# A change to a kernel

A Trainium2 kernel in raw Bass. Each change is traced through the code before it is run; then its result is given, and at the end why.

## The inputs

From the reference program:

~~~python
kernel_name = 'mk_perceiver_d2_seqx_r4_1e10bf'
~~~

The reference program's inputs, by name, type and shape:

~~~text
x: float32 [8, 64, 256]
ctx_1024: float32 [8, 1601, 256]
L0_xattn_Wq: float32 [256, 256]
L0_xattn_Wk: float32 [256, 256]
L0_xattn_Wv: float32 [256, 256]
L0_xattn_Wo: float32 [256, 256]
L0_attn_Wq: float32 [256, 256]
L0_attn_Wk: float32 [256, 256]
L0_attn_Wv: float32 [256, 256]
L0_attn_Wo: float32 [256, 256]
L0_attn_bo: float32 [256]
L0_ffn_Wg: float32 [256, 256]
L0_ffn_bg: float32 [256]
L0_ffn_We: float32 [8, 256, 256]
L0_ffn_be: float32 [8, 256]
L1_xattn_Wq: float32 [256, 256]
L1_xattn_bq: float32 [256]
L1_xattn_Wk: float32 [256, 256]
L1_xattn_bk: float32 [256]
L1_xattn_Wv: float32 [256, 256]
L1_xattn_bv: float32 [256]
L1_xattn_Wo: float32 [256, 256]
L1_xattn_bo: float32 [256]
L1_attn_A: float32 [64, 64]
L1_attn_B: float32 [64, 256]
L1_attn_C: float32 [256, 64]
L1_attn_gamma: float32 [256]
L1_attn_beta: float32 [256]
L1_ffn_router_gate: float32 [8, 256]
L1_ffn_w_gate: float32 [8, 1024, 256]
L1_ffn_router_up: float32 [8, 256]
L1_ffn_w_up: float32 [8, 1024, 256]
L1_ffn_router_down: float32 [8, 1024]
L1_ffn_w_down: float32 [8, 256, 1024]
~~~

## The kernel

This version passes the check below. Parts that the changes do not touch are left out, as marked.

~~~python
from contextlib import ExitStack
import concourse.bass as bass
import numpy as np
from concourse import mybir
F32 = mybir.dt.float32
F16 = mybir.dt.float16
U32 = mybir.dt.uint32
ALU = mybir.AluOpType
ACT = mybir.ActivationFunctionType
AX = mybir.AxisListType
P = 128
D = 256
KC = D // P
B = 8
G = 2 * B
NQ = 64
T = B * NQ
TT = T // P
H = 16
DH = D // H
NP = H // 2
S = 1601
KT = -(-S // P)
HALF = (S + 1) // 2
E = 8
FI = 1024
# ... lines 27 to 33 stand in the diff
M_SCALE = 64.0
LN_EPS = 1e-5
F32_MAX = 3.4028234663852886e38
CLAMP = 1e6
HALVES = [(0, HALF), (HALF, S - HALF)]
TILE_ROWS = [min(P, S - P * k) for k in range(KT)]
QUARTERS = [(0, HALF - HALF // 2), (HALF - HALF // 2, HALF // 2), (HALF, HALF // 2), (HALF + HALF // 2, HALF // 2)]
QW = QUARTERS[0][1]
V_TILES = [range(2 * v, min(2 * v + 2, KT)) for v in range((KT + 1) // 2)]
K_UNITS, V_UNITS = 8, len(V_TILES)
PROLOGUE_UNITS = ("Q K0 K1 P0 P1 K2 P2 K3 P3 V0 P4 P5 K4 P6 P7 K5 P8 K6 P9 V1 P10 K7 P11 N0 P12 N1 P13 N2 P14 P15 "
                  "T N3").split()
# ... lines 46 to 64 left out
PRING = 4
# ... lines 66 to 79 left out
def events(g, k):
    at = KT * g + k
# ... lines 82 to 127 left out
def users_before():
    before, last = {}, {3: ("q32_done", 1)}
    for name in PROLOGUE_UNITS:
        if name == "Q":
            continue
        r, at = (1 if name[0] == "N" else 0), place(name, True)
        before[name, r] = last.get(at)
        last[at] = read_by(name, r)
    before["q_turn", 0, 0], before["q_make", 0, 0] = None, event_read_by("q_turn", 0, 0)
    for g in range(G):
        for k in range(KT):
            for name in STEP_UNITS[k]:
                if name in ("S", "W") or not has_unit(name, g):
                    continue
                r, at = round_of(name, g), 3 if name == "O" else place(name, False)
                before[name, r] = last.get(at)
                last[at] = read_by(name, r)
# ... lines 145 to 149 left out
    last[3] = read_by("O", G - 1)
    for event in LAST:
        if event_read_by(*event):
            before[event] = last[3]
            last[3] = event_read_by(*event)
# ... lines 155 to 161 stand in the diff
    return max([m for m in range(n) if ctx_slot(m) == ctx_slot(n)], default=None)
def ctx_loads(n):
    return sum(ctx_slot(m) == ctx_slot(n) for m in range(n + 1))
def build(nc, d, out):
    with ExitStack() as ctx:
        def sb(stack, name, shape, dt=F32):
            return stack.enter_context(nc.sbuf_tensor(name, shape, dt))
        sems = {}
        def sem(name):
            if name not in sems:
                sems[name] = ctx.enter_context(nc.semaphore(name))
            return sems[name]
        def need(eng, name, value):
            if value > 0:
                eng.wait_ge(sem(name), value)
# ... lines 177 to 186 left out
        small = sb(ctx, "small", [P, 24])
# ... lines 188 to 197 left out
        topi = sb(ctx, "topi", [P, 3 * TT, 8], U32)
        topf = sb(ctx, "topf", [P, 3 * TT, 2])
        pr = sb(ctx, "pr", [P, 3 * TT, 2])
# ... lines 201 to 207 stand in the diff
        ones16 = sb(ctx, "ones16", [P, P], F16)
        xn = sb(ctx, "xn", [P, D])
        xnT = sb(ctx, "xnT", [P, KC, P])
        xh = sb(ctx, "xh", [P, KC, P], F16)
        xl = sb(ctx, "xl", [P, KC, P], F16)
# ... lines 213 to 226 left out
        with ExitStack() as s:
            st_s = sb(s, "st_s", [N, 2, NQ])
# ... lines 229 to 232 left out
            g_f = sb(s, "g_f", [P, D], U32)
        with ExitStack() as s:
            stage0 = sb(s, "stage0", [P, KC * 2 * D])
# ... lines 236 to 243 stand in the diff
        a_w = sb(ctx, "a_w", [P, D])
        a_wT = sb(ctx, "a_wT", [P, KC, P])
        a_z = sb(ctx, "a_z", [P, D])
# ... lines 247 to 268 left out
        ks = [sb(ctx, "ks0", [P, NP, S], F16)]
        with ExitStack() as s:
# ... lines 271 to 273 left out
            ih = sb(s, "ih", [P, IT, T], F16)
            il = sb(s, "il", [P, IT, T], F16)
            i32 = sb(s, "i32", [P, 2, T])
            sg = sb(s, "sg", [P, 3, T])
            ldT = sb(s, "ldT", [E, T])
        ks.append(sb(ctx, "ks1", [P, NP, S], F16))
        c32 = [c32a[:, 0, :], c32a[:, 1, :], c32b[:, 0, :], c32b[:, 1, :]]
        ch = [sb(ctx, f"ch{i}", [P, KC, S], F16) for i in range(2)]
        cl = [sb(ctx, f"cl{i}", [P, KC, S], F16) for i in range(2)]
        kh = sb(ctx, "kh", [P, 2, S], F16)
        kl = sb(ctx, "kl", [P, 2, S], F16)
# ... lines 285 to 292 stand in the diff
        rinv = sb(ctx, "rinv", [P, GROUPS, NQ])
        osum = sb(ctx, "osum", [P, GROUPS, NQ])
        ps = ctx.enter_context(nc.psum_tensor("ps", [P, 8, BANK], F32))
        flat = ps[:, :, :].rearrange("p b c -> p (b c)")
        slot = [flat[:, 2048:2560], flat[:, 2560:3072], flat[:, 3072:4096], flat[:, 1024:2048]]
        mid = ps[:, 3, :]
        pvb = ps[:, 2, 0:GROUPS * NQ].rearrange("p (g q) -> p g q", g=GROUPS)
        block = ctx.enter_context(nc.Block())
        def heads_by_dim(q):
            return q.rearrange("p (a c) -> p c a", a=H).unsqueeze(3).broadcast_to([P, DH, H, 4])
        @block.sync
        def _(sp):
            def load(dst, src, name):
                sp.dma_start(dst, src).then_inc(sem(name), 16)
            def load_ctx(n):
                b, (k0, w), kc = n // 4, HALVES[n % 4 // 2], n % 2
                if ctx_last(n) is not None:
                    sp.wait_ge(sem("clo_done"), ctx_last(n) + 1)
                load(c32[ctx_slot(n)][:, 0:w], d["ctxT"][b, :, kc, k0:k0 + w], f"ctx_in{ctx_slot(n)}")
            def load_stage(z):
                need(sp, "stage_lo", z - 1)
                if z < 2:
                    src = d["wkv"][z].rearrange("p k w c -> p (k w c)")
                elif z < 6:
                    src = d["fw"][:, (z - 2) // 2, 1024 * (z % 2):1024 * (z % 2) + 1024]
                if z < 6:
                    load(stage[z % 2][:, :], src, f"stage_in{z % 2}")
                else:
                    row = d["fb"][:, 1024 * (z % 2):1024 * (z % 2) + 1024]
                    load(stage[z % 2][64:65, :], row, f"stage_in{z % 2}")
                    load(stage[z % 2][96:97, :], row, f"stage_in{z % 2}")
            def restack(r, mt):
# ... lines 325 to 352 stand in the diff
                    load(d["cparts"][b, part], c[b % 2][:, :, :], f"parts_stored{b % 2}")
            def load_parts(r, h):
                u, b, (k0, w) = r % 2, r - B, HALVES[h]
                sp.wait_ge(sem(f"parts_stored{b % 2}"), 32 * (b // 2 + 1))
                sp.wait_ge(sem(f"parts_stored{u}"), 32 * (B // 2))
                sp.wait_ge(sem("v_mm"), V_UNITS * (r - 2) + (4 if h == 0 else V_UNITS))
                need(sp, f"parts_in{h}", 32 * b)
                for part, c in enumerate((ch, cl)):
                    load(c[u][:, :, k0:k0 + w], d["cparts"][b, part, :, :, k0:k0 + w], f"parts_in{h}")
            def event(name, layer, t):
                if name == "q_store":
                    store_queries(layer, t)
                elif name == "a_v":
                    sp.wait_ge(sem("a_v"), t + 1)
                    for n in range(2):
                        load(d["scratch"][2 * t + n].rearrange("h s c -> s h c"),
                             a_v[NQ * n:NQ * n + NQ, :].rearrange("s (h c) -> s h c", h=H), "scratch_out")
                elif name == "a_qk":
                    sp.wait_ge(sem("scratch_out"), 32 * (t + 1))
                    load(a_w[:, :], d["scratch"].rearrange("b h (q s) c -> (b h q) (s c)", q=4)[P * t:P * t + P, :],
                         "a_w_in")
            load(x[:, :, :], d["x"], "x_in")
# ... lines 375 to 382 stand in the diff
            load_high_queries(1)
            load_queries(1)
            restack(0, 1)
# ... lines 386 to 389 left out
            sp.wait_ge(sem("clo_done"), 8)
            load_stage(1)
            load_stage(2)
            load(wg[:, :, :], d["wg"], "wg_in")
            for g in range(G):
                for k in range(KT):
# ... lines 396 to 415 left out
                    if (g, k) == (2, 0):
                        sp.wait_ge(sem("stage_lo"), STAGE_JOBS)
                        load(aw[:, :, :, :], d["aw"], "aw_in")
                        sp.wait_ge(sem("q_mm"), TT)
                        load(wq[:, :, :], d["wq"][1], "wq1_in")
                    if (g, k) == (B, 8):
                        sp.wait_ge(sem("xo_mm"), TT)
                        load(wo[:, :, :], d["wo"][1], "wo1_in")
                    if (g, k) == (B + 3, 0):
                        sp.wait_ge(sem("f_m"), TT)
                        load(rows[:, 0:2, :], d["rows"][:, 4:6, :], "gamma_in")
                    if (g, k) == (G - 1, 1):
                        sp.wait_ge(sem("main_mm"), 2 * KT * (G - 1))
                        for w in range(3):
                            load(w32[:, w, :], d["wgu"][w], f"w_in{w}")
            for w in range(3, 2 * IT):
                sp.wait_ge(sem("wlo_done"), w - 2)
                load(w32[:, w % 3, :], d["wgu"][w], f"w_in{w % 3}")
            for e in range(E):
                w = 2 * IT + e
                sp.wait_ge(sem("wlo_done"), w - 2)
                load(w32[:, w % 3, :], d["wd"][e], f"w_in{w % 3}")
            sp.wait_ge(sem("x_final"), 1)
            load(out, x[:, :, :], "out_done")
            sp.wait_ge(sem("out_done"), 16)
        @block.gpsimd
        def _(pool):
            def load(dst, src, name):
                pool.dma_start(dst, src).then_inc(sem(name), 16)
# ... lines 445 to 447 left out
            def klo(r, ku):
                mt, (k0, w) = ku // 4, QUARTERS[ku % 4]
                pool.wait_ge(sem("khi_done"), K_UNITS * r + ku + 1)
                nc.gpsimd.tensor_tensor(kl[:, mt, k0:k0 + w], k32[:, ku % 2, 0:w], kh[:, mt, k0:k0 + w],
                                        ALU.subtract).then_inc(sem("klo_done"), 1)
            def event(name, layer, t):
                if name == "q_stats":
                    inverse_root(t)
                elif name in ("out", "a_x", "f_end", "g_stats", "m_stats"):
                    to = {"out": "s_" if layer else "a_", "a_x": "f_", "f_end": "q_", "g_stats": "g_",
# ... lines 458 to 463 stand in the diff
            load(sel[:, :], d["sel"], "const_in")
            load(wo[:, :, :], d["wo"][0], "wo0_in")
            load(am[:, 0, :, :], d["am"], "am_in")
            load(bT[:, :, :], d["bT"], "ssm_in")
            load(cT[:, :], d["cT"], "ssm_in")
            load(rw[:, :, :, :], d["rw"], "rw_in")
            load(rdw[:, :, :], d["rdw"], "rw_in")
            pool.wait_ge(sem("half_ready"), 1)
            inverse_root(0)
            nc.gpsimd.memset(v[:, :, :, DH:VW], 1.0).then_inc(sem("v_ones"), 1)
# ... lines 474 to 491 left out
        def _(pe):
            def mm(o, lhsT, rhs, start, stop, shared=False):
                return nc.tensor.matmul(o, lhsT, rhs, start=start, stop=stop, skip_group_check=shared)
# ... lines 495 to 497 left out
            def input_ready(r, h):
                if r < B:
                    pe.wait_ge(sem("clo_done"), 4 * r + 2 * h + 2)
                else:
                    for h_ in range(h + 1):
                        pe.wait_ge(sem(f"parts_in{h_}"), 32 * (r - B + 1))
# ... lines 504 to 513 left out
            def v_unit(r, vu, o):
                layer, u = r // B, r % 2
                input_ready(r, int(P * (V_TILES[vu][-1] + 1) > HALF))
                for i, kt in enumerate(V_TILES[vu]):
                    n = TILE_ROWS[kt]
                    for kc in range(KC):
                        for m, (c, w) in enumerate(((ch, wvh), (ch, wvl), (cl, wvh))):
                            last = mm(o[0:n, D * i:D * i + D], c[u][:, kc, P * kt:P * kt + n], w[layer][:, kc, :],
                                      kc == 0 and m == 0, kc == KC - 1 and m == 2)
                last.then_inc(sem("v_mm"), 1)
            def p_unit(r, i, o):
                j0, quarter = pairs_and_quarter(i)
                k0, w = QUARTERS[quarter]
                mt = j0 // 4
                if i == 0 and r == 0:
                    pe.wait_ge(sem("qbcur_first"), 1)
                elif i == 0:
# ... lines 531 to 538 stand in the diff
                    pe.wait_ge(sem("const_ready"), 1)
                pe.wait_ge(sem("m_ready"), r + 1)
                for j in range(NP):
                    last = mm(o[0:1, P * j:P * j + P], m16[:, j:j + 1], ident16[:, :], True, True)
                last.then_inc(sem("t_mm"), 1)
            def o_unit(r):
                pe.wait_ge(sem("o_copied"), r + 1)
                mm(mid[:, 0:GROUPS * NQ], sel[:, :], osum[:, :, :].rearrange("p g q -> p (g q)"), True,
                   True).then_inc(sem("o_mm"), 1)
            def run_unit(name, r, prologue=False):
# ... lines 549 to 557 left out
                elif letter == "T":
                    t_unit(r, o)
                else:
                    o_unit(r)
# ... lines 562 to 578 stand in the diff
                    need(pe, "o_copied", g)
                if k % 2 == 0:
                    pe.wait_ge(sem("v_done"), V_UNITS * g + k // 2 + 1)
                pe.wait_ge(sem("exp_done"), 2 * KT * g + 2 * k + 2)
# ... lines 583 to 589 stand in the diff
                for kc in range(KC):
                    last = mm(o, lhsT[kc], rhs[kc], kc == 0, kc == KC - 1)
                return last
            def event(name, layer, t):
# ... lines 594 to 597 left out
                if name.endswith("_turn"):
                    pe.wait_ge(sem("xn_ready"), turn_index(name, layer, t) + 1)
                    src = xm[:, t, :] if name[0] == "m" else xn[:, :]
# ... lines 601 to 603 left out
                elif name == "out":
                    if t == 0:
                        pe.wait_ge(sem(f"wo{layer}_in"), 16)
                    pe.wait_ge(sem("oT_done"), 2 * (B * layer + 2 * t + 2))
# ... lines 608 to 616 left out
                elif name == "power":
# ... lines 618 to 622 left out
                    mm(mid[0:N, N:2 * N], am[:, t, 0, :], am[:, t, 1, :], True, True).then_inc(sem("am_mm"), 1)
# ... lines 624 to 645 left out
                elif name == "a_x":
                    mm(mid[:, D:2 * D], a_m[:, :], a_z[:, :], True, True).then_inc(sem("a_x_mm"), 1)
# ... lines 648 to 683 left out
            pe.wait_ge(sem("ones_in"), 32)
# ... lines 685 to 764 left out
        def _(act):
            def split_stage(z):
                act.wait_ge(sem(f"stage_in{z % 2}"), 16 * (z // 2 + 1) if z < 6 else 16 * 5)
                s = stage[z % 2]
                if z < 2:
                    w = s[:, :].rearrange("p (k w c) -> p k w c", k=KC, w=2)
                    nc.scalar.activation(wkh[z][:, :, :], w[:, :, 0, :], ACT.Copy, scale=W_SCALE)
                    ins = nc.scalar.activation(wvh[z][:, :, :], w[:, :, 1, :], ACT.Copy, scale=W_SCALE)
                elif z < 6:
                    ins = nc.scalar.activation(fwh[:, (z - 2) // 2, 1024 * (z % 2):1024 * (z % 2) + 1024], s[:, :],
                                               ACT.Copy, scale=W_SCALE)
                else:
                    act.wait_ge(sem("fb_clear"), 1)
                    for r in (slice(64, 65), slice(96, 97)):
                        ins = nc.scalar.activation(fb[r, 1024 * (z % 2):1024 * (z % 2) + 1024], s[r, :], ACT.Copy,
                                                   scale=W_SCALE)
                ins.then_inc(sem("stage_hi"), 1)
            def split_ctx(n):
                g, i, s = n // 4, n % 4, ctx_slot(n)
                h, kc, u = i // 2, i % 2, g % 2
                k0, w = HALVES[h]
# ... lines 786 to 788 left out
                nc.scalar.activation(ch[u][:, kc, k0:k0 + w], c32[s][:, 0:w], ACT.Copy).then_inc(sem("chi_done"), 1)
            def after_unit(name, r, prologue=False):
                letter, i, layer = name[0], int(name[1:] or 0), r // B
                o = None if letter == "O" else slot[place(name, prologue)]
                if letter in "KN":
# ... lines 794 to 799 left out
                    if layer:
                        func, how["bias"] = ACT.Identity, bias[:, 1, mt:mt + 1]
                    nc.scalar.activation(k32[:, i % 2, 0:w], o[:, 0:w], func, **how).then_inc(sem("k32_done"), 1)
                    nc.scalar.activation(kh[:, mt, k0:k0 + w], o[:, 0:w], func, **how).then_inc(sem("khi_done"), 1)
                elif letter == "V" and layer == 0:
# ... lines 805 to 807 left out
                    need(act, "pv_mm", KT * (r - 1) + kts[-1] + 1)
                    nc.scalar.activation(v[0:n, kts[0]:kts[-1] + 1, :, 0:DH],
                                         o[0:n, 0:D * len(kts)].rearrange("p (k h d) -> p k h d", h=H, d=DH),
                                         ACT.Copy, scale=1 / W_SCALE).then_inc(sem("v_done"), 1)
# ... lines 812 to 826 stand in the diff
                if w == 2 * IT or w == 2 * IT + 1:
                    act.wait_ge(sem("gu_mm"), w - 1)
                elif w > 2 * IT:
# ... lines 830 to 832 left out
                nc.scalar.activation(wh[:, w % 2, :], w32[:, w % 3, :], ACT.Copy, scale=W_SCALE)\
                   .then_inc(sem("whi_done"), 1)
            def event(name, layer, t):
                if name.endswith("_turn"):
# ... lines 837 to 840 left out
                    if name == "f_turn":
                        act.wait_ge(sem("xnT_ready"), m + 1)
                        nc.scalar.activation(xh[:, :, :], xnT[:, :, :], ACT.Copy).then_inc(sem("xh_ready"), 1)
                elif name == "q_make":
# ... lines 845 to 847 left out
                    for mt in range(2):
                        o = mid[:, P * mt:P * mt + P]
                        if layer:
                            ins = nc.scalar.activation(q32[:, mt, :], o, ACT.Identity, bias=bias[:, 0, mt:mt + 1])
                        else:
                            ins = nc.scalar.activation(q32[:, mt, :], o, ACT.Copy)
                    ins.then_inc(sem("q32_done"), 1)
                elif name == "stage":
                    split_stage(t)
                elif name == "power":
                    act.wait_ge(sem("am_mm"), t + 1)
                    nc.scalar.activation(am[:, t + 1, :, :], mid[0:N, 0:2 * N].rearrange("p (w c) -> p w c", w=2),
# ... lines 860 to 866 stand in the diff
                elif name == "a_e":
                    act.wait_ge(sem("a_max"), t + 1)
                    nc.scalar.activation(a_e[:, :], mid[:, 0:H], ACT.Exp, scale=DH ** -0.5, bias=a_s[:, 1:2],
                                         accum_out=a_s[:, 2:3]).then_inc(sem("a_exp"), 1)
                elif name == "a_w":
                    act.wait_ge(sem("a_w_mm"), t + 1)
                    nc.scalar.activation(a_wT[:, :, :], mid[:, 0:D].rearrange("p (k c) -> p k c", k=KC), ACT.Copy)
                    nc.scalar.activation(a_m[:, :], mid[:, D:D + P], ACT.Copy).then_inc(sem("a_wT"), 1)
# ... lines 875 to 878 left out
                elif name[:2] == "f_" and name[2:].isdigit():
# ... lines 880 to 882 left out
                    for n in range(2):
                        q = 8 * t + 2 * i + n
                        need(act, "f_add", q - 3)
                        nc.scalar.activation(f_y[:, q % 4, :], mid[:, D * n:D * n + D], ACT.Relu,
                                             scale=f_w[:, 2 * i + n:2 * i + n + 1]).then_inc(sem("f_r"), 1)
# ... lines 888 to 928 left out
            def inner(it):
# ... lines 930 to 934 left out
                nc.scalar.activation(ih[:, it, :], i32[:, it % 2, :], ACT.Copy).then_inc(sem("ihi_done"), 1)
            def scale_tokens(i):
                r, e = i // E, i % E
                for t in range(TT):
                    ins = nc.scalar.activation(xc[:, 1, t, :], xm[:, t, :], ACT.Copy,
                                               scale=cmb[:, TT * r + t, e:e + 1])
                ins.then_inc(sem("xc_ready1"), 1)
# ... lines 942 to 959 left out
            nc.scalar.activation(ldT[:, :], ps[0:E, 4, :], ACT.Copy).then_inc(sem("ldT_ready"), 1)
# ... lines 961 to 966 left out
        def _(dve):
            chained = [0]
            def link(ins):
                chained[0] += 1
                ins.then_inc(sem("dve_chain"), 1)
# ... lines 972 to 979 left out
            def split_stage(z):
                dve.wait_ge(sem("stage_hi"), z + 1)
                s = stage[z % 2]
                if z < 2:
                    w = s[:, :].rearrange("p (k w c) -> p k w c", k=KC, w=2)
                    for n, (hi, lo) in enumerate(((wkh, wkl), (wvh, wvl))):
                        ins = nc.vector.scalar_tensor_tensor(lo[z][:, :, :], w[:, :, n, :], W_SCALE, hi[z][:, :, :],
                                                             ALU.mult, ALU.subtract)
                else:
# ... lines 989 to 993 left out
                    ins = nc.vector.scalar_tensor_tensor(lo, s, W_SCALE, hi, ALU.mult, ALU.subtract)
                ins.then_inc(sem("stage_lo"), 1)
            def split_ctx(n):
                g, i, s = n // 4, n % 4, ctx_slot(n)
                h, kc, u = i // 2, i % 2, g % 2
                k0, w = HALVES[h]
# ... lines 1000 to 1002 left out
            def after_unit(name, r, prologue=False):
                letter, i, layer = name[0], int(name[1:] or 0), r // B
                o = None if letter == "O" else slot[place(name, prologue)]
                if letter == "V" and layer == 1:
# ... lines 1007 to 1009 left out
                    need(dve, "pv_mm", KT * (r - 1) + kts[-1] + 1)
                    nc.vector.scalar_tensor_tensor(
                        v[0:n, kts[0]:kts[-1] + 1, :, 0:DH],
                        o[0:n, 0:D * len(kts)].rearrange("p (k h d) -> p k h d", h=H, d=DH), 1 / W_SCALE,
                        rows[0:n, 3, :].rearrange("p (h d) -> p h d", h=H).unsqueeze(1)
                        .broadcast_to([n, len(kts), H, DH]), ALU.mult, ALU.add).then_inc(sem("v_done"), 1)
                elif letter == "O":
                    divide(r, 0)
                elif letter == "P":
                    j0, quarter = pairs_and_quarter(i)
                    w = QUARTERS[quarter][1]
# ... lines 1021 to 1027 stand in the diff
                    dve.wait_ge(sem("max_done"), 2 * NP * (r + 1))
                    need(dve, "m_ready", r)
                    nc.vector.reduce_max(m32[:, :], mpart[:, :, :], AX.X).then_inc(sem("m32_done"), 1)
                    dve.wait_ge(sem("m32_done"), r + 1)
                    need(dve, "t_mm", r)
                    nc.vector.tensor_scalar(m16[:, :], m32[:, :], 1 / M_SCALE, None, ALU.mult)\
                      .then_inc(sem("m_ready"), 1)
            def divide(r, half):
                two = slice(2 * half, 2 * half + 2)
                dve.wait_ge(sem("o_mm"), r + 1)
                need(dve, "xo_mm", r // 2)
                nc.vector.reciprocal(rinv[:, two, :], mid[:, 2 * NQ * half:2 * NQ * half + 2 * NQ]
                                     .rearrange("p (g q) -> p g q", g=2)).then_inc(sem(f"o_inverse{half}"), 1)
                dve.wait_ge(sem(f"o_inverse{half}"), r + 1)
                nc.vector.tensor_tensor(oT[:, two, NQ * (r % 2):NQ * (r % 2) + NQ], osum[:, two, :],
                                        rinv[:, two, :], ALU.mult).then_inc(sem("oT_done"), 1)
            def take_sums(r):
                dve.wait_ge(sem("pv_mm"), KT * (r + 1))
                need(dve, "oT_done", 2 * r)
                nc.vector.tensor_copy(osum[:, :, :], pvb).then_inc(sem("o_copied"), 1)
            def split_w(w):
                dve.wait_ge(sem("whi_done"), w + 1)
                nc.vector.scalar_tensor_tensor(wl[:, w % 2, :], w32[:, w % 3, :], W_SCALE, wh[:, w % 2, :],
                                               ALU.mult, ALU.subtract).then_inc(sem("wlo_done"), 1)
            def leading_two(which, n):
                ins = None
                for i in range(3 * TT)[which]:
                    ins = nc.vector.max(top[:, i, :], lgm[:, i, :])
                link(ins)
                for i in range(3 * TT)[which]:
                    ins = nc.vector.max_index(topi[:, i, :], top[:, i, :], lgm[:, i, :])
# ... lines 1059 to 1062 left out
            def combine(which, n):
# ... lines 1064 to 1067 left out
                for i in range(3 * TT)[which]:
                    nc.vector.tensor_scalar(cmb[:, i, :], small[:, SM_IOTA:SM_IOTA + E], topf[:, i, 0:1],
                                            pr[:, i, 0:1], ALU.is_equal, ALU.mult)
                    ins = nc.vector.tensor_scalar(cmb2[:, i, :], small[:, SM_IOTA:SM_IOTA + E], topf[:, i, 1:2],
# ... lines 1072 to 1080 left out
            def event(name, layer, t):
                xt = x[:, t % TT, :]
                if name == "out":
                    dve.wait_ge(sem("xo_mm"), TT * layer + t + 1)
                    ins = nc.vector.tensor_tensor(xt, xt, mid[:, 0:D], ALU.add)
                    ins.then_inc(sem("x_added"), 1)
# ... lines 1087 to 1093 left out
                    norm(stats_index(name, layer, t), xm[:, t, :], xt).then_inc(sem("xn_ready"), 1)
                elif name == "stage":
                    split_stage(t)
                elif name == "w":
# ... lines 1098 to 1104 stand in the diff
                    link(nc.vector.reduce_max(a_s[:, 0:1], mid[:, 0:H], AX.X))
                    nc.vector.tensor_scalar(a_s[:, 1:2], a_s[:, 0:1], -(DH ** -0.5), None, ALU.mult)\
                      .then_inc(sem("a_max"), 1)
                elif name == "a_p":
                    dve.wait_ge(sem("a_exp"), t + 1)
                    link(nc.vector.reciprocal(a_s[:, 3:4], a_s[:, 2:3]))
                    link(nc.vector.tensor_scalar(a_p[:, :], a_e[:, :], a_s[:, 3:4], None, ALU.mult))
                    for n in range(2):
                        ins = nc.vector.tensor_tensor(
                            a_mT[:, NQ * n:NQ * n + NQ].rearrange("p (h q) -> p h q", q=4),
                            a_p[:, :].unsqueeze(2).broadcast_to([P, H, 4]),
                            small[:, SM_MIX + 4 * n:SM_MIX + 4 * n + 4].unsqueeze(1).broadcast_to([P, H, 4]), ALU.mult)
                    ins.then_inc(sem("a_mT"), 1)
# ... lines 1118 to 1130 left out
                elif name == "f_gate":
# ... lines 1132 to 1134 left out
                    nc.vector.tensor_scalar(f_s[:, 0:1], f_s[:, 2:3], -1.0, None, ALU.mult).then_inc(sem("f_m"), 1)
                elif name == "f_pick":
# ... lines 1137 to 1140 left out
                    link(nc.vector.tensor_scalar(f_s[:, 1:2], f_s[:, 2:3], 1 / W_SCALE, None, ALU.mult))
                    nc.vector.tensor_tensor(f_s[:, 2:3], f_s[:, 1:2], f_t[:, 0:1], ALU.mult)
                    link(nc.vector.tensor_scalar(f_m[:, :], f_i[:, 0:1], E - 1, None, ALU.bitwise_and))
                    link(nc.vector.tensor_copy(f_f[:, :], f_m[:, :]))
                    nc.vector.tensor_scalar(f_w[:, :], small[:, SM_IOTA:SM_IOTA + E], f_f[:, 0:1], f_s[:, 2:3],
                                            ALU.is_equal, ALU.mult).then_inc(sem("f_w"), 1)
                elif name in ("f_1", "f_2", "f_3"):
                    add_expert_pair(t, int(name[2]) - 1)
                elif name == "f_end":
                    add_expert_pair(t, 3)
                    dve.wait_ge(sem("f_add"), 8 * t + 8)
                    stats(xt)
# ... lines 1153 to 1166 stand in the diff
                    back = 1 << i
                    dve.wait_ge(sem("scan_mm"), 6 * t + i + 1)
                    nc.vector.tensor_tensor(st_s[:, :, back:NQ], st_s[:, :, back:NQ],
                                            mid[0:N, 0:2 * (NQ - back)].rearrange("n (b q) -> n b q", b=2),
# ... lines 1171 to 1191 left out
                elif name == "r_logits":
# ... lines 1193 to 1196 left out
                    leading_two(slice(t, 2 * TT, TT), t)
                elif name == "r_pick":
                    combine(slice(t, 2 * TT, TT), t)
# ... lines 1200 to 1202 left out
            split_stage(0)
            split_ctx(0)
            split_ctx(1)
# ... lines 1206 to 1212 stand in the diff
            dve.wait_ge(sem("ident_in"), 16)
            nc.vector.tensor_copy(ident16[:, :], ident[:, :]).then_inc(sem("const_ready"), 1)
            for name in PROLOGUE_UNITS:
# ... lines 1216 to 1222 left out
            dve.wait_ge(sem("max_done"), 2 * NP)
            nc.vector.memset(pvb, 0.0).then_inc(sem("pv_clear"), 1)
# ... lines 1225 to 1243 left out
            def scale_tokens(i):
# ... lines 1245 to 1247 left out
                for t in range(TT):
                    ins = nc.vector.tensor_scalar(xc[:, i % 2, t, :], xm[:, t, :], cmb[:, TT * r + t, e:e + 1], None,
                                                  ALU.mult)
                ins.then_inc(sem("xc_ready0"), 1)
# ... lines 1252 to 1262 left out
            for it in range(IT):
# ... lines 1264 to 1274 left out
                nc.vector.scalar_tensor_tensor(i32[:, it % 2, :], u_ps, 1 / (W_SCALE * W_SCALE), sg[:, 1, :],
                                               ALU.mult, ALU.mult).then_inc(sem("inter"), 1)
# ... lines 1277 to 1286 left out
            for e in range(E):
# ... lines 1288 to 1291 left out
                for t in range(TT):
                    o = ps[:, 2 * (e % 2) + t // 2, D * (t % 2):D * (t % 2) + D]
                    ins = nc.vector.scalar_tensor_tensor(x[:, t, :], o, cmb2[:, 2 * TT + t, e:e + 1], x[:, t, :],
                                                         ALU.mult, ALU.add)
                ins.then_inc(sem("y_added"), 1)
            dve.wait_ge(sem("y_added"), E)
            nc.vector.nop().then_inc(sem("x_final"), 1)
def lay_out(a):
# ... lines 1300 to 1315 left out
    d["sel"] = (np.arange(P)[:, None] == np.arange(P) // 32 * 32 + DH).astype(np.float32)
    d["fw"] = a["L0_ffn_We"].transpose(1, 0, 2).reshape(KC, P, E * D).transpose(1, 0, 2)
    d["fb"] = a["L0_ffn_be"].reshape(1, E * D)
    d["wg"] = chunks(a["L0_ffn_Wg"])
    d["am"] = np.stack([a["L1_attn_A"], a["L1_attn_A"].T], 1)
    d["bT"] = chunks(a["L1_attn_B"].T)
    d["cT"] = a["L1_attn_C"].T
    d["rw"] = np.stack([chunks(a["L1_ffn_router_gate"].T), chunks(a["L1_ffn_router_up"].T)], 2)
    d["rdw"] = chunks(a["L1_ffn_router_down"].T)
    gu = np.stack([a["L1_ffn_w_gate"], a["L1_ffn_w_up"]])
    d["wgu"] = gu.reshape(2, E, IT, P, KC, P).transpose(2, 0, 5, 4, 1, 3).reshape(2 * IT, P, KC * E * P)
# ... lines 1327 to 1340 stand in the diff
    from concourse.bass_utils import run_bass_kernel_spmd
    arrays = lay_out({k: np.asarray(w) for k, w in inputs.items()})
    nc = bacc.Bacc("TRN2", target_bir_lowering=False, num_devices=1)
    d = {k: nc.dram_tensor(f"in_{k}", w.shape, mybir.dt.from_np(w.dtype), kind="ExternalInput").ap()
# ... lines 1345 to 1351 stand in the diff
    return r.results[0]["out"].reshape(B, NQ, D)
~~~

## The check

Each version is built for the chip and then run in the instruction-level simulator with its race detector on. The run must end, and the outputs must be finite and agree with the reference within bounds. A version can fail by a data race, a semaphore race, a deadlock, NaN or inf, wrong values, a read of memory that it has not written, or a refusal by the build. The simulator fills memory that was never written with NaN and refuses most reads of bytes that still belong to an earlier tile.

## Change 1, to the kernel above

~~~diff
--- before.py
+++ after.py
@@ -27,7 +27,8 @@
 IT = FI // P
 N = 64
 BANK = 512
-STACK = 96
+SIDE = 64
+PARTS = 4
 VW = DH + 1
 GROUPS = H // 4
 W_SCALE = 256.0
@@ -155,7 +156,7 @@
     return before
 BEFORE = users_before()
 def pairs_and_quarter(i):
-    return (2 * (i // 4), i % 4) if i < NP else (NP // 2 + 2 * (i % 2), (i - NP) // 2)
+    return (i // 4, i % 4) if i < NP else (NP // 2 + i % 2, (i - NP) // 2)
 def ctx_slot(n):
     return n % 4 if n < 2 * 4 else n % 2
 def ctx_last(n):
@@ -201,7 +202,7 @@
         prt = sb(ctx, "prt", [P, 3 * TT, 2])
         cmb = sb(ctx, "cmb", [P, 3 * TT, E])
         cmb2 = sb(ctx, "cmb2", [P, 3 * TT, E])
-        SM_EVEN, SM_IOTA, SM_MIX = 0, 2, 10
+        SM_IOTA, SM_MIX, SM_HEAD = 2, 10, 18
         with ExitStack() as s:
             am = sb(s, "am", [N, 6, 2, N])
         fb = sb(ctx, "fb", [P, E * D], F16)
@@ -236,8 +237,7 @@
             q32 = sb(s, "q32", [P, 2, P])
             qh = sb(s, "qh", [P, 2, P], F16)
             ql = sb(s, "ql", [P, 2, P], F16)
-            qbh = sb(s, "qbh", [P, 2, 2, 2, NQ], F16)
-            qbl = sb(s, "qbl", [P, 2, 2, 2, NQ], F16)
+            qb = sb(s, "qb", [P, 2, 2, 2, 2, NQ], F16)
         a_q = sb(ctx, "a_q", [P, DH, H, 4])
         a_k = sb(ctx, "a_k", [P, D])
         a_v = sb(ctx, "a_v", [P, D])
@@ -285,8 +285,8 @@
         k32 = sb(ctx, "k32", [P, 2, QW])
         v = sb(ctx, "v", [P, KT, H, VW])
         p32 = sb(ctx, "p32", [P, PRING, H * NQ])
-        qcur = [sb(ctx, f"qcur{i}", [STACK + 1, NP, P], F16) for i in range(2)]
-        qbcur = [sb(ctx, f"qbcur{i}", [P, 2, P], F16) for i in range(2)]
+        qcur = [sb(ctx, f"qcur{i}", [P, NP, NQ], F16) for i in range(2)]
+        qbcur = [sb(ctx, f"qbcur{i}", [P, 2, 2, P], F16) for i in range(2)]
         mpart = sb(ctx, "mpart", [P, NP, 4])
         m32 = sb(ctx, "m32", [P, NP])
         m16 = sb(ctx, "m16", [P, NP], F16)
@@ -325,28 +325,29 @@
                 sp.wait_ge(sem("klo_done"), K_UNITS * r + 4 * mt + 4)
                 need(sp, "main_mm", 2 * KT * (r - 1) if r > 1 else 0)
                 for j in range(4):
-                    rr, pair = slice(32 * j, 32 * j + 32), 4 * mt + j
-                    load(ks[r % 2][0:32, pair, :], kh[rr, mt, :], f"stacked{mt}")
-                    load(ks[r % 2][32:64, pair, :], kl[rr, mt, :], f"stacked{mt}")
-                    load(ks[r % 2][64:96, pair, :], kh[rr, mt, :], f"stacked{mt}")
+                    for n, part in enumerate((kh, kl, kh)):
+                        load(ks[r % 2][n + 1:P:PARTS, 4 * mt + j, :], part[32 * j:32 * j + 32, mt, :], f"stacked{mt}")
             def load_queries(r):
                 layer, b = r // B, r % B
-                sp.wait_ge(sem("q_out"), 32 * (TT * layer + b // 2 + 1))
+                sp.wait_ge(sem("q_out"), 48 * (TT * layer + b // 2 + 1))
                 need(sp, "main_mm", 2 * KT * (r - 1) if r > 1 else 0)
-                for row, part in ((0, 0), (32, 0), (64, 1)):
-                    for mt in range(2):
-                        load(qcur[r % 2][row:row + 32, 4 * mt:4 * mt + 4, :],
-                             d["qscratch"][layer, part, :, mt, b, :].rearrange("(j r) c -> r j c", j=4), "qcur_in")
+                if r == 0:
+                    sp.wait_ge(sem("qcur_zero"), 1)
+                for n, part in enumerate((0, 0, 1)):
+                    heads = d["qscratch"][layer, part, :, NQ * b:NQ * b + NQ]
+                    load(qcur[r % 2][n + 1:P:PARTS, :, :], heads.rearrange("(j i) q -> i j q", j=NP), "qcur_in")
             def load_high_queries(r):
                 layer, b = r // B, r % B
-                sp.wait_ge(sem("q_out"), 32 * (TT * layer + b // 2 + 1))
+                sp.wait_ge(sem("q_out"), 48 * (TT * layer + b // 2 + 1))
                 need(sp, "p_mm", 2 * NP * (r - 1) if r > 1 else 0)
-                load(qbcur[r % 2][:, :, :], d["qscratch"][layer, 0, :, :, b, :], f"qbcur_in{r % 2}")
+                load(qbcur[r % 2][:, :, :, :], d["qbscratch"][layer, :, b, :, :, :], f"qbcur_in{r % 2}")
             def store_queries(layer, t):
                 sp.wait_ge(sem("qb_ready"), TT * layer + t + 1)
-                for part, q in enumerate((qbh, qbl)):
-                    load(d["qscratch"][layer, part, :, :, 2 * t:2 * t + 2, :],
-                         q[:, :, :, :, :].rearrange("p m b h q -> p m b (h q)"), "q_out")
+                for part, q in enumerate((qh, ql)):
+                    load(d["qscratch"][layer, part, :, P * t:P * t + P].rearrange("(m p) q -> p m q", m=2), q[:, :, :],
+                         "q_out")
+                load(d["qbscratch"][layer, :, 2 * t:2 * t + 2, :, :, :],
+                     qb[:, :, :, :, :, :].rearrange("p b m w h q -> p b m w (h q)"), "q_out")
             def store_parts(b):
                 sp.wait_ge(sem("clo_done"), 4 * b + 4)
                 for part, c in enumerate((ch, cl)):
@@ -375,8 +376,8 @@
             load_stage(0)
             for n in range(8):
                 load_ctx(n)
-            load(ks[0][STACK:STACK + 1, :, :], d["ones"], "ones_in")
-            load(ks[1][STACK:STACK + 1, :, :], d["ones"], "ones_in")
+            for u in range(2):
+                load(ks[u][0:P:PARTS, :, :], d["ones"], "ones_in")
             store_queries(0, 0)
             load_queries(0)
             restack(0, 0)
@@ -458,6 +459,8 @@
                           "m_stats": "m_"}[name]
                     inverse_root(stats_index(to, 1, t))
             nc.gpsimd.memset(half[:, :], -0.5).then_inc(sem("half_ready"), 1)
+            nc.gpsimd.memset(qcur[0][:, :, :], 0.0)
+            nc.gpsimd.memset(qcur[1][:, :, :], 0.0).then_inc(sem("qcur_zero"), 1)
             load(small[:, :], d["small"], "const_in")
             load(bias[:, :, :], d["bias"], "const_in")
             load(rows[:, :, :], d["rows"][:, 0:4, :], "const_in")
@@ -531,8 +534,9 @@
                     pe.wait_ge(sem(f"qbcur_in{r % 2}"), 16 * ((r + 1) // 2))
                 pe.wait_ge(sem("khi_done"), K_UNITS * r + 4 * mt + quarter + 1)
                 for n in range(2):
-                    rr = slice(32 * (j0 % 4 + n), 32 * (j0 % 4 + n) + 32)
-                    last = mm(o[:, BANK * n:BANK * n + w], qbcur[r % 2][rr, mt, :], kh[rr, mt, k0:k0 + w], True, True)
+                    rr = slice(SIDE * n, SIDE * n + SIDE)
+                    last = mm(o[:, BANK * n:BANK * n + w], qbcur[r % 2][rr, mt, j0 % 2, :], kh[rr, mt, k0:k0 + w], True,
+                              True)
                 last.then_inc(sem("p_mm"), 1)
             def t_unit(r, o):
                 if r == 0:
@@ -562,17 +566,18 @@
             def scores(g, k):
                 n, u = TILE_ROWS[k], g % 2
                 if k == 0:
-                    pe.wait_ge(sem("qcur_in"), 16 * 6 * (g + 1))
+                    pe.wait_ge(sem("qcur_in"), 16 * 3 * (g + 1))
                     pe.wait_ge(sem("row_done"), g + 1)
                     for mt in range(2):
                         pe.wait_ge(sem(f"stacked{mt}"), 16 * 12 * (g + 1))
-                for hb in range(2):
-                    need(pe, "exp_done", 2 * KT * g + 2 * k - 1 + hb)
-                    for jj in range(4):
-                        j = 4 * hb + jj
-                        last = mm(ps[0:n, hb, P * jj:P * jj + P], ks[u][0:STACK + 1, j, P * k:P * k + n], qcur[u][:, j, :],
+                need(pe, "exp_done", 2 * KT * g + 2 * k)
+                for j in range(NP):
+                    for side in range(2):
+                        rr = slice(SIDE * side, SIDE * side + SIDE)
+                        last = mm(ps[0:n, side, NQ * j:NQ * j + NQ], ks[u][rr, j, P * k:P * k + n], qcur[u][rr, j, :],
                                   True, True)
-                    last.then_inc(sem("main_mm"), 1)
+                        if j == NP - 1:
+                            last.then_inc(sem("main_mm"), 1)
             def weigh(g, k):
                 n, buf = TILE_ROWS[k], (KT * g + k) % PRING
                 if k == 0:
@@ -583,7 +588,8 @@
                 for gr in range(GROUPS):
                     for c in range(4):
                         h = 4 * gr + c
-                        last = mm(pvb[32 * c:32 * c + VW, gr, :], v[0:n, k, h, :], p32[0:n, buf, NQ * h:NQ * h + NQ],
+                        at = BANK * (h % 2) + NQ * (h // 2)
+                        last = mm(pvb[32 * c:32 * c + VW, gr, :], v[0:n, k, h, :], p32[0:n, buf, at:at + NQ],
                                   k == 0 and gr == 0, k == KT - 1, True)
                 last.then_inc(sem("pv_mm"), 1)
             def project(o, lhsT, rhs):
@@ -812,15 +818,18 @@
                 elif letter == "T":
                     act.wait_ge(sem("t_mm"), r + 1)
                     need(act, "main_mm", 2 * KT * (r - 1))
-                    nc.scalar.activation(qcur[r % 2][STACK:STACK + 1, :, :],
-                                         o[0:1, :].rearrange("p (j q) -> p j q", j=NP), ACT.Copy, scale=-1.0)\
-                       .then_inc(sem("row_done"), 1)
+                    act.wait_ge(sem("qcur_in"), 16 * 3 * (r + 1))
+                    for side in range(2):
+                        ins = nc.scalar.activation(qcur[r % 2][SIDE * side:SIDE * side + 1, :, :],
+                                                   o[0:1, :].rearrange("p (j s q) -> p s j q", j=NP, s=2)[:, side],
+                                                   ACT.Copy, scale=-1.0)
+                    ins.then_inc(sem("row_done"), 1)
             def exps(g, k):
                 n, step = TILE_ROWS[k], KT * g + k
                 need(act, "pv_mm", step - PRING + 1)
-                for hb in range(2):
-                    act.wait_ge(sem("main_mm"), 2 * step + hb + 1)
-                    nc.scalar.activation(p32[0:n, step % PRING, BANK * hb:BANK * hb + BANK], ps[0:n, hb, :],
+                for side in range(2):
+                    act.wait_ge(sem("main_mm"), 2 * step + side + 1)
+                    nc.scalar.activation(p32[0:n, step % PRING, BANK * side:BANK * side + BANK], ps[0:n, side, :],
                                          ACT.Exp, scale=DH ** -0.5).then_inc(sem("exp_done"), 1)
             def split_w(w):
                 act.wait_ge(sem(f"w_in{w % 3}"), 16 * (w // 3 + 1))
@@ -860,7 +869,7 @@
                                          ACT.Copy).then_inc(sem("am_pow"), 1)
                 elif name == "a_qk":
                     act.wait_ge(sem("stage_lo"), STAGE_JOBS)
-                    act.wait_ge(sem("q_out"), 32 * (TT + t))
+                    act.wait_ge(sem("q_out"), 48 * (TT + t))
                     act.wait_ge(sem("a_qk_mm"), t + 1)
                     nc.scalar.activation(a_q[:, :, :, :], heads_by_dim(mid[:, 0:D]), ACT.Copy)
                     nc.scalar.activation(a_k[:, :], mid[:, D:2 * D], ACT.Copy).then_inc(sem("a_qk"), 1)
@@ -1021,7 +1030,7 @@
                     dve.wait_ge(sem("p_mm"), 2 * NP * r + i + 1)
                     if i == 0:
                         need(dve, "m32_done", r)
-                    nc.vector.reduce_max(mpart[:, j0:j0 + 2, quarter],
+                    nc.vector.reduce_max(mpart[:, j0:j0 + 3:2, quarter],
                                          o.rearrange("p (b c) -> p b c", b=2)[:, :, 0:w],
                                          AX.X).then_inc(sem("max_done"), 1)
                 elif letter == "T":
@@ -1098,7 +1107,7 @@
                     split_w(t)
                 elif name == "a_v":
                     dve.wait_ge(sem("a_v_mm"), t + 1)
-                    dve.wait_ge(sem("q_out"), 32 * (TT + t))
+                    dve.wait_ge(sem("q_out"), 48 * (TT + t))
                     nc.vector.tensor_copy(a_v[:, :], mid[:, 0:D]).then_inc(sem("a_v"), 1)
                 elif name == "a_e":
                     dve.wait_ge(sem("a_e_mm"), t + 1)
@@ -1153,14 +1162,13 @@
                 elif name == "q_store":
                     q = TT * layer + t
                     dve.wait_ge(sem("q32_done"), q + 1)
+                    need(dve, "q_out", 48 * q)
                     link(nc.vector.tensor_copy(qh[:, :, :], q32[:, :, :]))
                     link(nc.vector.tensor_tensor(ql[:, :, :], q32[:, :, :], qh[:, :, :], ALU.subtract))
-                    need(dve, "q_out", 32 * q)
-                    for dst, src in ((qbh, qh), (qbl, ql)):
-                        for side in range(2):
-                            ins = nc.vector.tensor_scalar(dst[:, :, :, side, :],
-                                                          src[:, :, :].rearrange("p m (b q) -> p m b q", b=2),
-                                                          small[:, SM_EVEN + side:SM_EVEN + side + 1], None, ALU.mult)
+                    for n in range(4):
+                        ins = nc.vector.tensor_scalar(qb[:, :, :, n // 2, n % 2, :],
+                                                      qh[:, :, :].rearrange("p m (b q) -> p b m q", b=2),
+                                                      small[:, SM_HEAD + n:SM_HEAD + n + 1], None, ALU.mult)
                     ins.then_inc(sem("qb_ready"), 1)
                 elif name in ("s_0", "s_1", "s_2", "s_3", "s_4", "s_5"):
                     i = int(name[2])
@@ -1206,7 +1214,7 @@
             dve.wait_ge(sem("const_in"), 64)
             event("q_store", 0, 0)
             dve.wait_ge(sem("qb_ready"), 1)
-            nc.vector.tensor_copy(qbcur[0][:, :, :].rearrange("p m (h q) -> p m h q", h=2), qbh[:, :, 0, :, :])\
+            nc.vector.tensor_copy(qbcur[0][:, :, :, :].rearrange("p m w (h q) -> p m w h q", h=2), qb[:, 0, :, :, :, :])\
               .then_inc(sem("qbcur_first"), 1)
             split_ctx(2)
             split_ctx(3)
@@ -1327,14 +1335,15 @@
     d["wd"] = a["L1_ffn_w_down"].reshape(E, D, IT, P).transpose(0, 3, 2, 1).reshape(E, P, IT * D)
     d["ident"] = np.eye(P, dtype=np.float32)
     small = np.zeros((P, 24), np.float32)
-    small[:, 0] = np.arange(P) % 32 < DH
-    small[:, 1] = np.arange(P) % 32 >= DH
     small[:, 2:2 + E] = np.arange(E)
     for n in range(2):
         for q in range(4):
             small[:, 10 + 4 * n + q] = (np.arange(P) // NQ == n) & (np.arange(P) % 4 == q)
+    small[:, 18:22] = np.arange(P)[:, None] // DH % 4 == np.arange(4)
     d["small"] = small
-    d["ones"] = np.full((1, NP, S), M_SCALE, np.float16)
+    ones = np.zeros((2, DH, NP, S), np.float16)
+    ones[:, 0] = M_SCALE
+    d["ones"] = ones.reshape(2 * DH, NP, S)
     return {k: np.ascontiguousarray(w) for k, w in d.items()}
 def kernel(**inputs):
     import concourse.bacc as bacc
@@ -1345,7 +1354,8 @@
          for k, w in arrays.items()}
     d["scratch"] = nc.dram_tensor("scratch", (B, H, NQ, DH), F32, kind="Internal").ap()
     d["cparts"] = nc.dram_tensor("cparts", (B, 2, P, KC, S), mybir.dt.float16, kind="Internal").ap()
-    d["qscratch"] = nc.dram_tensor("qscratch", (2, 2, P, 2, B, 2 * NQ), mybir.dt.float16, kind="Internal").ap()
+    d["qscratch"] = nc.dram_tensor("qscratch", (2, 2, D, T), mybir.dt.float16, kind="Internal").ap()
+    d["qbscratch"] = nc.dram_tensor("qbscratch", (2, P, B, 2, 2, 2 * NQ), mybir.dt.float16, kind="Internal").ap()
     out = nc.dram_tensor("out", (T, D), F32, kind="ExternalOutput").ap()
     build(nc, d, out.rearrange("(t p) c -> p t c", p=P))
     r = run_bass_kernel_spmd(nc, [{f"in_{k}": w for k, w in arrays.items()}], core_ids=[0])
~~~

### Trace

1. Hunks.
- `STACK` gives way to `SIDE = 64` and `PARTS = 4`. `pairs_and_quarter` gets a new j0.
- `SM_HEAD` = columns 18..21 of `small`. `qb` replaces `qbh`/`qbl`. `qcur` becomes [128, 8, 64], `qbcur` [128, 2, 2, 128].
- `restack`, `load_queries` and the ones load write partitions with stride 4. `q_out` steps by 48, `qcur_in` by 48. New semaphore `qcur_zero`, raised by GpSimd memsets.
- `p_unit`: two 64-row tiles. `scores`: j outer, side inner, bank = side. `weigh`: new column `at`.
- ScalarE T unit writes `qcur` rows 0 and 64. `exps` is only renamed.
- VectorE: `mpart[:, j0:j0 + 3:2]`, `q_store` rewritten. Host: `small`, `ones`, `qscratch`, `qbscratch`.

2. Layout of `ks` and `qcur`.
`ks[n + 1:P:4, 4mt+j]` has 32 partitions: n=0 gives 1..125, n=2 gives 3..127. Source row 32j+i lands on partition 4i+n+1.
Rows i<16 (even head of the pair) fall in 0..63, and i≥16 fall in 64..127.
`heads` is [256, 64], split (j i) with j=8, i=32. `qscratch` row m·128+p equals dimension 32·pair+i, which matches the key rows.
Parts (kh, kl, kh) against (qh, qh, ql) give hh, lh, hl, as before.
Partitions 0, 4, 8, … of `ks` take `ones`: reshape (2,16) puts 64.0 at i=0 and i=16, that is partitions 0 and 64, and zero elsewhere.
The same partitions of `qcur` are zero from the memset, apart from 0 and 64, which the T unit writes. All 128 rows of both operands are written.

3. Is the strided partition DMA legal?
The Trainium skill, page "DMA: Bandwidth & Descriptors", says the partition comes from dim 0 and warns only of partition steps in later dims. Here the step is in dim 0. Whether the builder accepts a step of 4 there, the Trainium skill does not say. This stays open as a refusal risk.

4. Semaphore counts.
- `q_out`: two loads plus one per store = 48. The four printed waits use 48.
- `qcur_in`: 3 loads = 48 per round. TensorE and ScalarE wait 48(g+1).
- `stacked{mt}`: 4×3 = 12 loads, 16·12 kept. `ones_in`: 2 loads, wait 32 kept.
- Could round r+1's loads fill the count for round r? For r+1 ≥ 2 the loads wait `main_mm` ≥ 26r, which does not cover round r's T unit by itself. The placement of these calls is left out. The passing TensorE wait had the same shape; ScalarE's new wait sits at the T unit, which must finish before `scores(r, 0)` through `row_done`.
- In the prologue `load_queries(0)` and `load_queries(1)` are separated by `restack(0, 0)` and omitted lines, so the separation cannot be settled.

5. Memset ordering.
`load_queries(0)` waits `qcur_zero`, and every later load follows on the same sequencer. The increment is on the second memset only. The page on GPSIMD gives per-core order, and each core owns the same partitions in both memsets, so completion of the second implies the first. ScalarE's row write follows through `qcur_in`.

6. Maxima.
- i=0..3: j0=0. i=4..7: j0=1. i=8: (4,0); i=9: (5,0); i=15: (5,3).
- n=0 contracts rows 0..63 (pairs 4mt, 4mt+1) and n=1 rows 64..127. Mask `p // 16 % 4 == 2w+h` with w = j0%2 selects pair 4mt+w for n=0 and 4mt+2+w for n=1.
- `mpart[:, j0:j0+3:2]` gives j0 and j0+2, so {0,2}, {1,3}, {4,6}, {5,7} are all covered. Bound 5+3 = 8 fits.
- The two row tiles write separate banks, `BANK * n`.
- T unit: column 128j+64s+q goes to row 64s, pair j. Correct, and start partitions 0 and 64 are legal.

7. `q_store`.
`need(dve, "q_out", 48 * q)` moved ahead of the `qh` copy, which protects the DMA reads of `qh` and `ql`. `qb_ready` fires on the last `qb` write, after the linked writes of `qh` and `ql`. `qb` is the same size as the two tensors it replaces: 2048 B. `qbcur` grows 512 B each and `qcur` shrinks 1024 B each. Space is no concern.

8. `weigh`.
Head h=2j+side sits in bank side, column 64j. `at = 512(h%2) + 64(h//2)` matches: h=15 gives 960..1023.

9. `scores` against `exps`, write after read.
Old wait per bank: 2·step−1+hb, meaning the same bank's exp of the previous step. New wait: `exp_done` ≥ 2·step, both exps of the previous step. At step 0 `need` skips. At step 1 the wait is 2. At the last step, 207, it is 414, and the exps raise 416 in total. This is stronger than before. A cycle with the omitted issue order? Exps of step s−1 need only scores(s−1) and `pv_mm` ≥ s−4, both earlier. No deadlock shows.

10. `scores` against `exps`, overlap within a step.
Issue order ends (j=7, side 0) with increment 2s+1, then (j=7, side 1) with increment 2s+2. Exp side 0 waits 2s+1 and reads bank 0 while the last matmul writes bank 1: different banks.
Is all of bank 0 complete at 2s+1? The Trainium skill, page "TensorE: Matmul & The Clock Gate", states that matmuls start and end in program order, tiled ones included. Closed.
Row tiles: side 0 (rows 0..63) writes only bank 0 and side 1 (rows 64..127) only bank 1. No bank takes two row tiles within `scores`.
Every matmul has start=True on its own columns, which clears bits and leaves data, and nothing accumulates there.

11. Neighbouring matmuls in shared banks.
Banks 0 and 1 are used by no `slot` entry: slot 3 is columns 1024..2047, banks 2–3. In `p_unit`, the second bank of a two-bank slot now always takes row tile 64. Reuse is guarded by `BEFORE`, which is unchanged.

12. Counts that depend on `main_mm`.
There are still two increments per step. `need(..., 2·KT·(r−1))` means all scores of round r−2 are done, freeing `ks[r%2]` and `qcur[r%2]`. The last increment is on the final matmul, so it covers both sides.
The T unit write of rows 0 and 64 is disjoint from the DMA rows and is ordered after them as well.

13. Aliasing.
`qb` shares scope with `q32`, `qh` and `ql`, overlaid by `a_k`, `a_v`, `a_w` and `a_wT`. The overlay waits are now `q_out` ≥ 48(TT+t), the same store index as before.
`ks[0]` precedes a scope and `ks1` overlays the first tensors of that scope, which are used after the main loop. The ones load now touches more partitions at the same time as before, in tensors already reserved on all partitions.

14. Weighing.
Indices, masks, counts and banks agree throughout, and no certain fault shows. Remaining risks, in order:
- refusal of the stride-4 partition DMA;
- a race detector that treats the interleaved partition writes of concurrent DMAs as overlapping;
- the shared `qcur_in` counter with ScalarE's new wait.

The riskiest access is exp side 0 reading bank 0 while TensorE is still running. It is closed by the `main_mm` increment at `j == NP - 1` and by side 1 writing bank 1. The forecast is a pass.

Verdict before the run: it passes the check (chance of passing: 66 in 100).

### Result

The version passed the check.

## Why change 1 passed

A near version failed with a data race:

~~~text
RaceCondition: Single-core race (core 0)
WRITE(qcur1) without proper synchronization with prior op WRITE(qcur1) that updates qcur_in to 736, but this WRITE only waited on qcur_in >= 720. The prior op is SDMA packets on HWDGE queue of SP (qSPDynamicHW) engines 0,1,2,3,4,5,6,7,8,9,10,11,12,13,14,15 (#566 on engine 0).
The two writes touch different bytes of one aligned 4-byte SBUF block, which the hardware read-modify-writes as a unit.
[cut]
~~~

From that version to this one:

~~~diff
--- before.py
+++ after.py
@@ -819,6 +819,5 @@
                     act.wait_ge(sem("t_mm"), r + 1)
                     need(act, "main_mm", 2 * KT * (r - 1))
-                    if r == 0:
-                        act.wait_ge(sem("qcur_zero"), 1)
+                    act.wait_ge(sem("qcur_in"), 16 * 3 * (r + 1))
                     for side in range(2):
                         ins = nc.scalar.activation(qcur[r % 2][SIDE * side:SIDE * side + 1, :, :],
~~~

The exposed place is `qcur`, written by the strided loads `qcur[r % 2][n + 1:P:PARTS, :, :]` and by ScalarE's T unit on partitions 0 and 64. The line that holds it is `act.wait_ge(sem("qcur_in"), 16 * 3 * (r + 1))`.

The near version lacked that wait and waited on `qcur_zero` for r = 0 only. In its message, 720 = 48·15 is the count after round 14, likely inherited from TensorE's wait in `scores`. 736 is the first load of round 15 into `qcur1` (n = 0, partitions 1, 5, …). The later write is the T unit for r = 15: its wait is the only thing that differs between the two versions, and the T unit for r = 13 ends before round 15's loads are issued. The new wait there is 768, which covers 736. For r = 0 it also follows `qcur_zero`, since `load_queries(0)` waits on it.

The deciding rule comes from the message: unordered writes, one by an engine and one by a DMA, within one aligned 4-byte SBUF block race. By the code, the two writes lie on different partitions, and the Trainium skill, page "SBUF — State Buffer", gives each partition its own address range. The message and that page disagree, so harm on a chip is unclear (not run). The old kernel needed no such wait: its row sat on partition 96, outside the loads' range 0..95. Why round 15 is the one named depends on left-out lines.

The trace in hindsight. Step 12 held the deciding fact, "ordered after them as well", but as an aside. Step 14 ranked that wait as a risk and named the exp read as riskiest.

Step 4 is false twice. "The four printed waits use 48": there are five (`load_queries`, `load_high_queries`, `a_qk`, `a_v`, `q_store`). "`restack(0, 0)` and omitted lines": nothing is omitted; only `restack(0, 0)` and `load_high_queries(1)` stand between.

Steps 9 and 11 rested on left-out lines, and step 13's `ks1` overlay on a guess about allocation. The result settles that the build accepts the stride-4 DMA and that the detector flags neither the interleaved loads nor the shared `qcur_in`. Chip behaviour: not run.

To carry over. When a relayout interleaves an engine-written row among partitions that a strided DMA fills in the same tensor, check that the engine waits for that round's full DMA count, even though the partitions are disjoint. Run the count for the last round as well as the first.
